# A change to a kernel

A Trainium2 kernel in raw Bass. Each change is traced through the code before it is run; then its result is given, and at the end why.

## The inputs

From the reference program:

~~~python
kernel_name = 'mk_macaron_d2_jaxref_r4_6942e6'
~~~

The reference program's inputs, by name, type and shape:

~~~text
L0_attn_x: float32 [4, 1024, 256]
L0_attn_W_attn: float32 [256, 768]
L0_attn_W_proj: float32 [256, 256]
L0_ffn_ln_g: float32 [256]
L0_ffn_ln_b: float32 [256]
L0_ffn_Wr: float32 [256, 7]
L0_ffn_W1: float32 [7, 256, 1024]
L0_ffn_W3: float32 [7, 256, 1024]
L0_ffn_W2: float32 [7, 1024, 256]
L0_ffn_W1s: float32 [256, 1024]
L0_ffn_W3s: float32 [256, 1024]
L0_ffn_W2s: float32 [1024, 256]
L1_attn_qW: float32 [4, 64, 64]
L1_attn_qb: float32 [4, 64]
L1_attn_kW: float32 [4, 64, 64]
L1_attn_kb: float32 [4, 64]
L1_attn_vW: float32 [4, 64, 64]
L1_attn_vb: float32 [4, 64]
L1_attn_oW: float32 [4, 64, 64]
L1_attn_ob: float32 [4, 64]
L1_attn_J: float32 [256]
L1_ffn_gate_query: float32 [16, 256]
L1_ffn_log_temp: float32 []
L1_ffn_w1: float32 [16, 256, 1024]
L1_ffn_b1: float32 [16, 1024]
L1_ffn_w2: float32 [16, 1024, 256]
L1_ffn_b2: float32 [16, 256]
~~~

## The kernel

This version passes the check below. Parts that the changes do not touch are left out, as marked.

~~~python
import numpy as np
import concourse.bass as bass
from concourse import mybir
from contextlib import ExitStack
F32 = mybir.dt.float32
F32R = mybir.dt.float32r
BF16 = mybir.dt.bfloat16
U32 = mybir.dt.uint32
ALU = mybir.AluOpType
ACT = mybir.ActivationFunctionType
AX = mybir.AxisListType.X
class Tok:
# ... lines 13 to 22 left out
class Lane:
# ... lines 24 to 31 left out
    def __call__(self, fn, *waits):
        t = Tok(self)
        ws = list(flat(waits)) + self.pending
# ... lines 35 to 42 left out
    def dma(self, fn, *waits):
        i = self.dn % len(self.dsems)
        self.dn += 1
        old = self.dlast[i]
        t = Tok(None, self.dsems[i], (old.val if old else 0) + 16)
        ws = list(flat(waits)) + self.pending + ([old] if old else [])
        self.pending = []
        for w in ws:
            w.used = True
        self.dlast[i] = t
        self.q.append((fn, ws, t, 16))
        return t
# ... lines 55 to 78 left out
class Ring:
    def __init__(self, views):
        self.views, self.free, self.turn = views, [[] for _ in views], list(range(len(views)))
    def take(self):
        assert self.turn, "every buffer is held"
        i = self.turn.pop(0)
        return i, self.views[i], self.free[i]
    def give(self, i, *toks):
        self.turn.append(i)
        self.free[i] = list(flat(toks))
def macaron_kernel(nc, A, out, span=(0, 6)):
    ctx = ExitStack()
    with ctx:
        T, NT, D, FF = 4096, 32, 256, 1024
        E0, CAP0 = 7, 732
        at = [16512]
        phase_no = [0]
        def place(name, shape, dt=F32):
            n = int(np.prod(shape[1:])) * (2 if dt == BF16 else 4)
            v = nc.alloc_sbuf_tensor_at(f"{name}_{phase_no[0]}", shape, dt, offset=at[0])
            at[0] += (n + 31) // 32 * 32
            assert at[0] <= 229344, (name, at[0])
            return v
# ... lines 102 to 119 left out
        XN = nc.dram_tensor("xn_scratch", (T, D), F32, kind="Internal").ap()
# ... lines 121 to 145 left out
        def sm(*shape):
            n = int(np.prod(shape))
            off = sm_at[0]
            sm_at[0] += n
            assert sm_at[0] <= 952
            v = SM[:, off:off + n]
            if len(shape) == 1:
                return v
            names = "abcd"[:len(shape)]
            return v.rearrange(f"p ({' '.join(names)}) -> p {' '.join(names)}",
                               **{c: s for c, s in zip(names[1:], shape[1:])})
# ... lines 157 to 160 left out
        def mm(o, l, r, start, stop, *waits):
            return pe(lambda e: e.matmul(o, l, r, start=start, stop=stop, skip_group_check=True), *waits)
        def tr(o, i, *waits):
            k = i.shape[0]
            return pe(lambda e: e.transpose(o, i, IDENT[0:k, 0:k]), *waits)
        def act_f(o, i, f, *waits, bias=0.0, scale=1.0, acc=None):
            return act(lambda e: e.activation(o, i, f, bias=bias, scale=scale, accum_out=acc), *waits)
        def cp(ln, o, i, *waits):
            if ln is act:
                return act(lambda e: e.activation(o, i, ACT.Copy), *waits)
            return ln(lambda e: e.tensor_copy(o, i), *waits)
        def tt(ln, o, a, b, op, *waits):
            return ln(lambda e: e.tensor_tensor(o, a, b, op), *waits)
        def ts(ln, o, a, s1, s2, op0, op1, *waits):
            if s2 is None:
                return ln(lambda e: e.tensor_scalar(o, a, s1, None, op0), *waits)
            return ln(lambda e: e.tensor_scalar(o, a, s1, s2, op0, op1), *waits)
# ... lines 178 to 183 left out
        def mset(ln, o, v, *waits):
            return ln(lambda e: e.memset(o, v), *waits)
# ... lines 186 to 203 left out
        R = sm(NT)
        S1, S2, S3, S4 = sm(8), sm(8), sm(8), sm(8)
        GB = sm(2, 2)
        ROWG, ROWS = sm(64), sm(64)
# ... lines 208 to 223 left out
        def load(dst, src, *waits):
            return sp.dma(lambda e: e.dma_start(dst, src, allow_slow_non_contiguous=True), *waits)
# ... lines 226 to 245 left out
        def stats_steps(g, twice, *waits):
# ... lines 247 to 251 left out
            ta = []
# ... lines 253 to 267 left out
        def normalised(dst, i, *waits):
            return ts(dve, dst, X[:, i, :], MV[:, i, 0:1], R[:, i:i + 1], ALU.subtract, ALU.mult, *waits)
# ... lines 270 to 282 left out
        def sink(bs, psr, ZR, HR, GQT, ET, T3, E3, small, dsts, out_, ln_, *waits):
            nb = len(bs)
            m3, q3, m1, mb, dg, cm = small
            tl, txn = [], []
            ahead = stats_steps(bs[0], False)
            for x, b in enumerate(bs):
# ... lines 289 to 303 left out
                for i in range(10):
                    if i >= 2:
# ... lines 306 to 313 left out
                        if not wide:
                            t = ts(dve, T3[:, x, i - 2], o, ET, None, ALU.mult, None, t, waits)
# ... lines 316 to 390 left out
        def mm3(o, lh, ll, rh, rl, start, stop, *waits):
            mm(o, lh, rh, start, False, *waits)
            mm(o, ll, rh, False, False)
            return mm(o, lh, rl, False, stop)
        def split(h, l, x, ln, *waits):
            t = cp(ln, h, x, *waits)
            t2 = tt(dve, l, x, h.bitcast(F32), ALU.subtract, t)
            return [t, t2]
        def ffn0(first):
# ... lines 400 to 405 left out
            WST = nc.alloc_sbuf_tensor_at(f"WST_{phase_no[0]}", [128, 2, 1536], F32, offset=229344 - 12288)
# ... lines 407 to 420 left out
            WSR = Ring([WST[:, k, :] for k in range(2)])
# ... lines 422 to 426 left out
            def stage(k):
                if k >= len(wseq):
                    return
                e_, jp = wseq[k]
                w1, w3, w2 = ((A["L0_ffn_W1s"], A["L0_ffn_W3s"], A["L0_ffn_W2s"]) if e_ is None else
                              (A["L0_ffn_W1"][e_], A["L0_ffn_W3"][e_], A["L0_ffn_W2"][e_]))
                m, st, wt = WSR.take()
                fs = slice(256 * jp, 256 * jp + 256)
                tl = [load(st[:, 0:512].rearrange("p (c f) -> p c f", c=2), cpf(w1)[:, :, fs], wt),
                      load(st[:, 512:1024].rearrange("p (c f) -> p c f", c=2), cpf(w3)[:, :, fs], wt),
                      load(st[:, 1024:1536].rearrange("p (j d) -> p j d", j=2), cpf(w2)[:, 2 * jp:2 * jp + 2, :], wt)]
                staged[k] = (m, st, tl)
# ... lines 439 to 471 left out
            if first:
                ZR = cut(RT, 1480, 1536)
# ... lines 474 to 483 left out
            def front():
# ... lines 485 to 487 left out
                for g in range(4):
# ... lines 489 to 491 left out
                    for h in range(2 * g, 2 * g + 2):
                        te = []
                        for c in range(2):
# ... lines 495 to 501 left out
                            hs = slice(512 * h, 512 * h + 512)
# ... lines 503 to 510 left out
                    for h in range(2 * g, 2 * g + 2):
                        n, LB, wt = up_ps.take()
                        hs = slice(512 * h, 512 * h + 512)
# ... lines 514 to 543 left out
                n1, PB, wt1 = up_ps.take()
# ... lines 545 to 596 left out
            def transposes(e_, last_shared):
# ... lines 598 to 600 left out
                for h in range(2):
                    for c in range(2):
# ... lines 603 to 610 left out
                        hs = slice(366 * h, 366 * h + 366)
# ... lines 612 to 629 left out
            prev = None
            aux = iter(())
            def down(ui, j, hh, thh, m):
                e_, u = units[ui]
                N, tn = (1024, 128) if e_ is None else (CAP0, 122)
                nt = N // tn
                n, fw, tw = ready[4 * ui + j // 2]
                for k in range(nt):
# ... lines 638 to 640 left out
                    ts_ = slice(tn * k, tn * k + tn)
# ... lines 642 to 668 left out
            for ui, j in steps:
                e_, u = units[ui]
                kw = 4 * ui + j // 2
                if e_ is None:
# ... lines 673 to 675 left out
                    NH = 512
                else:
# ... lines 678 to 680 left out
                    NH = 366
# ... lines 682 to 684 left out
                for h in range(2):
                    hs = slice(NH * h, NH * h + NH)
                    ps = []
                    for y in range(2):
                        n_, pb, wt = up_ps.take()
                        for c in range(2):
                            o_ = 512 * y + 256 * c + 128 * (j % 2)
                            t = mm3(pb[:, 0:NH], fw[:, 0, o_:o_ + 128], fw[:, 1, o_:o_ + 128], rh[c][:, hs],
                                    rl[c][:, hs], c == 0, c == 1, tw, tin, wt)
# ... lines 694 to 701 left out
                    t3 = split(hh[:, 0, hs], hh[:, 1, hs], pr[:, 0:NH], act, t2, wh)
# ... lines 703 to 706 left out
                if prev is not None:
                    down(*prev)
                prev = (ui, j, hh, thh, mh)
                if j % 2 == 0:
                    stage(kw + 2)
                    make(kw + 1)
                if e_ is None:
# ... lines 714 to 719 left out
                    if u == 3 and j == 7:
                        down(*prev)
                        prev = None
# ... lines 723 to 733 left out
            down(*prev)
            barrier()
            GR = Ring([WST[:, k // 6, 256 * (k % 6):256 * (k % 6) + 256] for k in range(12)])
            rows, gate = res["rows"], res["gate"]
            def gather(i, s):
                n, gb_, wt = GR.take()
                t = pool.dma(lambda e: e.indirect_dma_start(
                    out=gb_, out_offset=None, in_=YE,
                    in_offset=bass.IndirectOffsetOnAxis(ap=ROWG.bitcast(U32)[:, NT * s + i:NT * s + i + 1], axis=0)),
                    tye, wt, rows)
# ... lines 744 to 750 left out
            for g in range(4):
                late[g] = lambda g=g: gathers(g)
        def attn0():
            new_phase()
            ln_exp[0] = True
            sm_at[0] = sm_keep
            psum = Ring([bank(i) for i in range(8)])
# ... lines 758 to 764 stand in the diff
            KT, V, LM = place("KT", [128, 2, 1024]), place("V", [128, 8, 256]), place("LM", [128, 4, 64])
            BQ = place("BQ", [128, 2, 8, 64])
            KD, M, NA = (place(n_, [128, 8, 128]) for n_ in ("KD", "M", "NA"))
# ... lines 768 to 779 stand in the diff
            twa = load(WA[:, :, :], cpf(A["L0_attn_W_attn"]))
            twp = load(WP[:, :, :], cpf(A["L0_attn_W_proj"]))
            t = mset(pool, BON[:, :], 0.0)
            t = mset(pool, BON[0:64, 0:64], 1.0, t)
            tc = [mset(pool, BON[64:128, 64:128], 1.0, t)]
            for (v, s) in ((I7, 7.0), (I15, 15.0), (I3, 3.25)):
                tc.append(asel(v[:, :], [[-1, 128]], ALU.not_equal, s, 0, 1, mset(pool, v[:, :], 0.0)))
# ... lines 787 to 797 stand in the diff
            def p4(pb):
                return pb.rearrange("p (k m) -> p k m", m=128)
            def front(b):
                prev = fend[b - 1]
                QT, BK, ZB = QTs[b % 2], BKs[b % 2], ZBs[b % 2]
                pq = [prev, bend[b - 2]]
                tr_ = late_stats(b, False)
                yield
                tz = [normalised(ZB_[:, i, :], 8 * b + i, tr_, prev) for i in range(8)]
                th = []
                for h in range(2):
                    te = []
                    for c in range(2):
                        n, pb, wt = psum.take()
                        for k in range(4):
                            t = tr(pb[:, 128 * k:128 * k + 128], ZB_[:, 4 * h + k, 128 * c:128 * c + 128],
                                   tz[4 * h + k], wt, t_id)
                        t = cp(act, HB[:, c, 512 * h:512 * h + 512], pb, t, prev)
                        psum.give(n, t)
                        te.append(t)
                        yield
                    th.append(te)
                tqk = {}
                for which, dst, base in ((0, QT, 0), (1, KT, 256)):
                    for c in range(2):
                        for h in range(2):
                            n, pb, wt = psum.take()
                            for k in range(2):
                                t = mm(pb, WA[:, k, base + 128 * c:base + 128 * c + 128],
                                       HB[:, k, 512 * h:512 * h + 512], k == 0, k == 1, twa, th[h], wt)
                            t = cp(act, dst[:, c, 512 * h:512 * h + 512], pb, t, pq)
                            psum.give(n, t)
# ... lines 830 to 832 left out
                for which, src, B in ((0, QT, BQ), (1, KT, BK)):
                    for c in range(2):
                        lm = LM[:, 2 * which + c, :]
                        t = red(lm, src[:, c, :].rearrange("p (l s) -> p l s", s=16), ALU.add, tqk[which, c], prev)
                        tb[which, c] = tt(dve, B[:, c], lm.unsqueeze(1).broadcast_to([128, 8, 64]),
                                          MK[:, :].unsqueeze(2).broadcast_to([128, 8, 64]), ALU.mult, t, tc, pq)
                tv = []
                for i in range(8):
                    n, pb, wt = psum.take()
                    for k in range(2):
                        t = mm(pb[:, 0:256], HB[:, k, 128 * i:128 * i + 128], WA[:, k, 512:768],
                               k == 0, k == 1, twa, th[i // 4], wt)
                    t = cp(act, V[:, i, :], pb[:, 0:256], t, prev)
                    psum.give(n, t)
                    tv.append(t)
# ... lines 848 to 850 left out
                for c in range(2):
                    n, pb, wt = psum.take()
                    for k in range(4):
                        q = BQ[:, c, 2 * k:2 * k + 2, :].rearrange("p a b -> p (a b)")
                        kk = BK[:, c, 2 * k:2 * k + 2, :].rearrange("p a b -> p (a b)")
                        t = mm(pb[:, 128 * k:128 * k + 128], q, kk, True, True, tb[0, c], tb[1, c], wt)
                    pv = p4(pb)
                    t1 = cp(dve, KN[0:64, 4 * c:4 * c + 4, :], pv[0:64, :, 0:64], t, prev)
                    t2 = cp(dve, KN[64:128, 4 * c:4 * c + 4, :], pv[64:128, :, 64:128], t, prev)
                    psum.give(n, t1, t2)
                    tkn += [t1, t2]
                yield
                bc = lambda v: v.unsqueeze(2).broadcast_to([128, 8, 64])
# ... lines 864 to 870 left out
                tkd = [cp(dve, KD[0:64, :, 0:64], KN[0:64], tkn, tc, prev),
                       cp(dve, KD[64:128, :, 64:128], KN[64:128], tkn, tc, prev)]
                yield
                n, pb, wt = psum.take()
                t = mm(pb, BON[:, :], KN[:, :, :].rearrange("p a b -> p (a b)"), True, True, tkn, tc, wt)
                t = red(DEN, pb.rearrange("p (a b) -> p a b", b=64), ALU.max, t, prev)
                psum.give(n, t)
                tden = rcp(DEN, DEN, t)
                tkt = []
                for h in range(2):
                    n, pb, wt = psum.take()
                    for k in range(4):
                        t = tr(pb[:, 128 * k:128 * k + 128], KD[:, 4 * h + k, :], tkd, wt)
                    t = cp(act, KTR[:, 4 * h:4 * h + 4, :], p4(pb), t, prev)
                    psum.give(n, t)
# ... lines 886 to 888 left out
                for h in range(2):
                    n, pb, wt = psum.take()
                    for k in range(4):
                        kt = KTR[:, 4 * h + k, :]
                        t = mm(pb[:, 128 * k:128 * k + 128], kt, kt, True, True, tkt[h], wt)
                    tM[h] = tt(dve, M[:, 4 * h:4 * h + 4, :], p4(pb),
                               DEN[:, 4 * h:4 * h + 4].unsqueeze(2).broadcast_to([128, 4, 128]), ALU.mult,
                               t, tden, prev)
                    psum.give(n, tM[h])
                yield
                tF = {}
                def inverse(h):
                    tm = tM[h]
                    hs = slice(4 * h, 4 * h + 4)
                    bi = lambda I: I[:, :].unsqueeze(1).broadcast_to([128, 4, 128])
                    for it in range(6):
                        t = stt(NA[:, hs], M[:, hs], -1.0, bi(I7), ALU.mult, ALU.add, tm, tc, prev)
                        for stage in range(2):
                            n, pb, wt = psum.take()
                            for k in range(4):
                                t2 = mm(pb[:, 128 * k:128 * k + 128], M[:, 4 * h + k, :], NA[:, 4 * h + k, :],
                                        True, True, t, tm, wt)
                            if stage == 0:
                                t = stt(NA[:, hs], p4(pb), -1.0, bi(I15), ALU.mult, ALU.add, t2)
                            else:
                                t = stt(F[:, it, hs], p4(pb), -0.25, bi(I3), ALU.mult, ALU.add, t2, prev)
                            psum.give(n, t)
                            yield
                        tF[it, h] = t
                        if it == 5:
                            return
                        n, pb, wt = psum.take()
                        for k in range(4):
                            t2 = mm(pb[:, 128 * k:128 * k + 128], M[:, 4 * h + k, :], F[:, it, 4 * h + k, :],
                                    True, True, t, tm, wt)
# ... lines 924 to 930 stand in the diff
                    q = BQ[:, c, 2 * (p % 4):2 * (p % 4) + 2, :].rearrange("p a b -> p (a b)")
                    bs = []
                    for h in range(2):
                        n, pb, wt = psum.take()
                        t = mm(pb, q, KT[:, c, 512 * h:512 * h + 512], True, True, tb[0, c], tqk[1, c], wt)
                        bs.append((n, pb, t))
                    tm = [red(NMXH[:, 2 * p + h:2 * p + h + 1], bs[h][1], ALU.max, bs[h][2], prev)
                          for h in range(2)]
                    t = tt(dve, NMX[:, p:p + 1], NMXH[:, 2 * p:2 * p + 1], NMXH[:, 2 * p + 1:2 * p + 2], ALU.max, tm)
                    tn = ts(dve, NMX[:, p:p + 1], NMX[:, p:p + 1], -1.0, None, ALU.mult, None, t)
                    te = []
                    for h in range(2):
                        t = act_f(e0[:, 512 * h:512 * h + 512], bs[h][1], ACT.Exp, tn, we,
                                  bias=NMX[:, p:p + 1], acc=NSH[:, 2 * p + h:2 * p + h + 1])
                        psum.give(bs[h][0], t)
                        te.append(t)
                    yield
                    t = tt(dve, NSUM[:, p:p + 1], NSH[:, 2 * p:2 * p + 1], NSH[:, 2 * p + 1:2 * p + 2], ALU.add, te)
                    ts_ = rcp(NSUM[:, p:p + 1], NSUM[:, p:p + 1], t)
                    n1, nt, wn = NTR.take()
                    tt_ = []
                    for h in range(2):
                        n, pb, wt = psum.take()
                        for k in range(4):
                            t = tr(pb[:, 128 * k:128 * k + 128], e0[:, 512 * h + 128 * k:512 * h + 128 * k + 128],
                                   te, wt)
                        t = cp(act if h else dve, nt[:, 4 * h:4 * h + 4, :], p4(pb), t, wn)
                        psum.give(n, t)
# ... lines 959 to 1003 stand in the diff
            def l_tile(b, i):
                QT, BK, ZB = QTs[b % 2], BKs[b % 2], ZBs[b % 2]
                tqk, tb, tzb = made[b]
                ms, sv, wsv = SR.take()
                my, yy, wyy = YR.take()
                tys = []
                for c in range(2):
                    mx, sm_, ri = (sv[:, k, 8 * c:8 * c + 8] for k in range(3))
                    n, pb, wt = psum.take()
                    t = mm(pb, QT[:, c, 128 * i:128 * i + 128], BK[:, c].rearrange("p a b -> p (a b)"),
                           True, True, tqk[0, c], tb[1, c], wt)
                    pv = pb.rearrange("p (a b) -> p a b", b=64)
                    m, le, wl = LE.take()
                    t = red(mx, pv, ALU.max, t, wsv)
                    t = tt(dve, le[:, :, :], pv, mx.unsqueeze(2).broadcast_to([128, 8, 64]), ALU.subtract, t, wl)
                    psum.give(n, t)
                    te = act_f(le[:, :, :], le[:, :, :], ACT.Exp, t)
# ... lines 1021 to 1057 stand in the diff
                psum.give(n, t)
                tX[gi] = [t]
                yield
            def back(b):
# ... lines 1062 to 1068 stand in the diff
                            live.remove(g_)
                        yield
                bend[b] = [pe.last, dve.last, act.last]
            act(lambda e: e.preload_act_table_set("natural_log_exp_and_others"))
            for _ in front(0):
                pass
            for b in range(4):
                bk = back(b)
                if b < 3:
                    due = 0.0
                    for _ in front(b + 1):
                        due += BSTEP
                        while due >= 1:
                            due -= 1
                            next(bk, None)
                for _ in bk:
                    pass
        def ffn1():
            new_phase()
            ln_exp[0] = True
            sunk = list(sunk_)
            sunk_.clear()
            sm_at[0] = sm_keep
            up_ps = Ring([bank(i) for i in range(6)])
            low = at[0]
            WSR = Ring([place(f"WS{k}", [128, 1024])[:, :] for k in range(3)])
            FWR = Ring([place(f"FW{k}", [128, 2, 1024], F32R)[:, :, :] for k in range(3)])
            XTR = Ring([place(f"XT{k}", [128, 2, 2, 256], F32R)[:, :, :, :] for k in range(2)])
            HHR = Ring([place(f"HH{k}", [128, 2, 512], F32R)[:, :, :] for k in range(2)])
            GLR = Ring([place(f"GL{k}", [128, 512])[:, :] for k in range(2)])
            GRR = Ring([place(f"GR{k}", [128, 256])[:, :] for k in range(6)])
            YER = Ring([place(f"YE{k}", [128, 2, 256])[:, :, :] for k in range(2)])
            high = at[0]
            Y = place("Y", [128, 8, 4, 256])
            ZR = Ring([place(f"ZR{k}", [128, 256])[:, :] for k in range(4)])
            HR = Ring([place(f"HR{k}", [128, 256])[:, :] for k in range(4)])
            TT, EE, A2 = place("TT", [128, 4, 8, 16]), place("EE", [128, 4, 8, 16]), a2_at_top()
# ... lines 1106 to 1110 left out
            IDXF, GTE = place("IDXF", [128, 128]), place("GTE", [128, 128])
            IDU = place("IDU", [128, 64])[:, :].bitcast(U32)
            IDL, IDG, GG = sm(4, 8), sm(2, 16), sm(2, 16)
            ET = sm(1)
# ... lines 1115 to 1121 left out
            def stage(k):
                if k >= NW:
                    return
                e_, jp = k // 4, k % 4
                m, st, wt = WSR.take()
                tl = [load(st[:, 0:512].rearrange("p (c f) -> p c f", c=2),
                           cpf(A["L1_ffn_w1"][e_])[:, :, 256 * jp:256 * jp + 256], wt),
                      load(st[:, 512:1024].rearrange("p (j d) -> p j d", j=2),
                           cpf(A["L1_ffn_w2"][e_])[:, 2 * jp:2 * jp + 2, :], wt)]
                staged[k] = (m, st, tl)
            def make(k):
                if k >= NW:
                    return
                m, st, tl = staged.pop(k)
                n, fw, wt = FWR.take()
                t = split(fw[:, 0, 0:512], fw[:, 1, 0:512], st[:, 0:512], act, tl, wt)
                t2 = split(fw[:, 0, 512:1024], fw[:, 1, 512:1024], st[:, 512:1024], dve, tl, wt)
                WSR.give(m, t, t2)
                ready[k] = (n, fw, t + t2)
            for k in range(3):
                stage(k)
            n, pb, wt = up_ps.take()
            t0 = tr(pb[:, 0:128], GTE[:, :], tb1, wt, t_id)
            tb1 = cp(dve, B1[:, :, :].rearrange("p e j -> p (e j)"), pb[:, 0:128], t0)
            up_ps.give(n, tb1)
            tgt, tet = gate_constants(GQ, GQT[:, :, :], ET, up_ps)
            made = []
            wg = [tgt, tet]
            if sunk:
                gens = [sink((3,), up_ps, ZR, HR, GQT, ET, TT[:, 0:1], EE[:, 0:1], sink_small(1), [A2[:, :, 3, :]],
                             made, act, wg)]
            else:
                gens = [sink((2 * x, 2 * x + 1), up_ps, ZR, HR, GQT, ET, TT[:, 2 * x:2 * x + 2],
                             EE[:, 2 * x:2 * x + 2], sink_small(2), [A2[:, :, 2 * x + y, :] for y in range(2)],
                             made, act, wg) for x in range(2)]
            while gens:
                for g_ in list(gens):
                    if next(g_, "end") == "end":
                        gens.remove(g_)
            made += sunk
            t_aff = [m_[0] for m_ in made]
            txn = [m_[1] for m_ in made]
# ... lines 1164 to 1166 left out
            for h in range(2):
                n, pb, wt = up_ps.take()
                for k in range(4):
                    t2 = tr(pb[0:64, 128 * k:128 * k + 128], A2[:, 4 * h + k].rearrange("p b e -> p (b e)"),
                            t_aff, wt)
                t2 = cp(act, AT[0][0:64, 512 * h:512 * h + 512], pb[0:64, :], t2)
# ... lines 1173 to 1182 left out
            ta = [cp(dve, IDXF[0:64, 64 * x:64 * x + 64], IDU[0:64, :], t1) for x in range(2)]
            tb = cp(dve, GTE[0:64, 64:128], GTE[0:64, 0:64], t)
            n, pb, wt = up_ps.take()
            t1 = tr(pb[:, 0:64], IDXF[0:64, :], ta, wt)
            t2 = tr(pb[:, 64:128], GTE[0:64, :], tb)
            pi = pb[:, 0:64].rearrange("p (c x e) -> p c x e", c=2, x=2)
            pj = pb[:, 0:64].rearrange("p (b k x) -> p b k x", b=4, x=2)
            pg = pb[:, 64:128].rearrange("p (c x e) -> p c x e", c=2, x=2)
            tig, ti, tg = [], [], []
            for x in range(2):
                hs = slice(64 * x, 64 * x + 64)
                tig.append(tt(dve, IDG.bitcast(U32)[hs], pi[hs, :, x, :], BOFF[hs], ALU.add, t1, t2, t_bo))
                ti.append(cp(dve, IDL[hs], pj[hs, :, :, x], t1, t2))
# ... lines 1196 to 1212 stand in the diff
                    GRR.give(n, t)
                    cs = slice(128 * bb, 128 * bb + 128)
                    pv = pb[:, 0:256].rearrange("p (c s) -> p c s", c=2)
                    t = cp(act, xt[:, 0, :, cs], pv, t, wx)
                    t2 = tt(dve, xt[:, 1, :, cs], pv, xt[:, 0, :, cs].bitcast(F32), ALU.subtract, t)
                    up_ps.give(nb, t2)
                    txt += [t, t2]
                    yield
# ... lines 1221 to 1225 left out
            def down(e_, jp, hh, thh, m):
                n, fw, tw = ready[4 * e_ + jp]
                yb = PS[:, 6 + e_ % 2, :]
                for bb in range(2):
                    ys = slice(256 * bb, 256 * bb + 256)
                    for jj in range(2):
                        cs = slice(512 + 256 * jj, 768 + 256 * jj)
                        ms = slice(256 * jj + 128 * bb, 256 * jj + 128 * bb + 128)
                        t = mm3(yb[:, ys], hh[:, 0, ms], hh[:, 1, ms], fw[:, 0, cs], fw[:, 1, cs],
                                jp + bb + jj == 0, False, thh, tw, yfree[e_ % 2] if jp == 0 else None)
                HHR.give(m, t)
                FWR.give(n, t)
                if jp == 3:
                    for bb in range(2):
                        t = mm(yb[:, 256 * bb:256 * bb + 256], ONES[0:1, :], B2[0:1, e_ % 2], False, True, b2s[e_])
                    b2free[e_] = [t]
                    my, ye, wy = YER.take()
                    ty = [ts(dve, ye[:, bb, :], yb[:, 256 * bb:256 * bb + 256], GG[:, bb, e_:e_ + 1], None,
                             ALU.mult, None, t, wy, tg) for bb in range(2)]
                    yfree[e_ % 2] = ty
                    td = []
                    x = e_ % 2
                    for b in range(4):
                        td.append(load(Y[64 * x:64 * x + 64, e_ // 2, b, :], ye[64 * (b % 2):64 * (b % 2) + 64, b // 2, :],
# ... lines 1250 to 1262 stand in the diff
                nb, pb, wt = up_ps.take()
                for jj in range(2):
                    for c in range(2):
                        o_ = 256 * c + 128 * jj
                        t = mm3(pb[:, 256 * jj:256 * jj + 256], fw[:, 0, o_:o_ + 128], fw[:, 1, o_:o_ + 128],
                                xt[:, 0, c, :], xt[:, 1, c, :], c == 0, c == 1, tw, txt, wt)
                if jp == 3:
                    XTR.give(m0, t)
                m, gl, wg = GLR.take()
                tge = []
                for jj in range(2):
                    tge.append(act_f(gl[:, 256 * jj:256 * jj + 256], pb[:, 256 * jj:256 * jj + 256],
                                     ACT.Gelu_apprx_tanh, t, wg, tb1, bias=B1[:, e_, 2 * jp + jj:2 * jp + jj + 1]))
                up_ps.give(nb, tge)
                mh, hh, wh = HHR.take()
                thh = split(hh[:, 0, :], hh[:, 1, :], gl, act, tge, wh)
                GLR.give(m, thh)
                if prev is not None:
                    down(*prev)
                prev = (e_, jp, hh, thh, mh)
                stage(k + 3)
                make(k + 2)
                next(aux, None)
                if jp == 3:
                    for _ in aux:
                        pass
            down(*prev)
            thead = [pe.last, dve.last, act.last, tY[-2:], [t for t in sp.dlast if t]]
            at[0] = low
            SR = Ring([place(f"SS{k}", [128, 512], F32R)[:, :] for k in range(16)])
            YF = Ring([place(f"YF{k}", [128, 2, 8, 256], F32R)[:, :, :, :] for k in range(2)])
            assert at[0] <= high
            cmb = Ring([bank(i) for i in range(6)])
            for b in range(4):
                m, yf, wy = YF.take()
                tyf = split(yf[:, 0], yf[:, 1], Y[:, :, b, :], act, tY, wy, thead)
                for h in range(2):
                    ss = []
                    for ep in range(8):
                        n, s_, wt = SR.take()
                        t = ts(dve, s_, IOT[:, 512 * h:512 * h + 512], IDL[:, b, ep:ep + 1], None, ALU.is_equal, None,
                               wt, t_io, thead, ti)
                        ss.append((n, s_, t))
                    for i2 in range(2):
                        n, pb, wt = cmb.take()
                        for i in range(2):
                            for ep in range(8):
                                for x in range(2):
                                    tk = slice(128 * (2 * i2 + i), 128 * (2 * i2 + i) + 128)
                                    t = mm(pb[:, 256 * i:256 * i + 256], ss[ep][1][:, tk], yf[:, x, ep, :],
# ... lines 1313 to 1318 left out
                    for n, _, _ in ss:
                        SR.give(n, t)
                YF.give(m, t)
        def attn1():
# ... lines 1323 to 1330 left out
            QS = Ring([place(f"QS{k}", [128, 4, 1024], BF16) for k in range(2)])
            KS = Ring([place(f"KS{k}", [128, 4, 1024], BF16) for k in range(2)])
            PR = Ring([place(f"P{k}", [128, 4, 1024]) for k in range(2)])
            Vs = [place(f"V{k}", [128, 8 * 272 + 16]) for k in range(2)]
# ... lines 1335 to 1341 left out
            GQT, ET, small = sm(2, 16), sm(1), sink_small(1)
            ZR = Ring([place("ZR0", [128, 256])[:, :]])
            HR = Ring([place("HR0", [128, 256])[:, :]])
# ... lines 1345 to 1349 left out
            SGN, BQK, BB = sm(2, 4), sm(2, 2, 4), sm(2, 4)
            BVO = place("BVO", [128, 2, 256])
            assert at[0] <= 229344 - 2048, at[0]
            JB, JK = OC[:, 0:256], OC[:, 256:512]
            BTS = [v.rearrange("p (k o) -> p k o", k=4) for v in (OC[:, 512:768], OC[:, 768:1024])]
            CB = sm(1)
            SP_ = Ring([pair(0), pair(2)])
            OP = pair(4)
            misc = Ring([bank(6), bank(7)])
            tw = {}
            WL = {nm: QLs[0][:, :, :].rearrange("p c t -> p (c t)")[:, 256 * k:256 * k + 256].rearrange(
                "p (w o) -> p w o", w=4) for k, nm in enumerate("qkvo")}
            tvp = [mset(pool, Vs[k][:, :], 1.0) for k in range(2)]
# ... lines 1363 to 1369 left out
            def prep(b):
                prev = pend[b - 1]
                V = Vs[b % 2]
                tr_ = late_stats(b, False)
                tz = [normalised(ZB_[:, i, :], 8 * b + i, tr_, prev) for i in range(8)]
                yield
                th = []
                for h in range(2):
                    te = []
# ... lines 1379 to 1468 left out
                def together(*gens):
                    gens = list(gens)
# ... lines 1471 to 1488 left out
            for nm, dst in (("q", WQ), ("k", WKK), ("v", WV)):
# ... lines 1490 to 1492 left out
                for (ci, co), (wi, sg) in QM.items():
                    hs = slice(64 * (ci % 2), 64 * (ci % 2) + 64)
# ... lines 1495 to 1589 left out
            for b, g in order:
                V = Vs[b % 2]
# ... lines 1592 to 1600 left out
                def pv(kt, m, pr, te, h):
# ... lines 1602 to 1609 left out
                for kt in range(8):
                    m, pr, wp = PR.take()
                    te = []
# ... lines 1613 to 1682 left out
def build(nc, arrays, span=(0, 6)):
    A = {}
    for name, a in arrays.items():
        A[name] = nc.dram_tensor(name + "_dram", a.shape, mybir.dt.from_np(a.dtype), kind="ExternalInput").ap()
# ... lines 1687 to 1697 left out
~~~

## The check

Each version is built for the chip and then run in the instruction-level simulator with its race detector on. The run must end, and the outputs must be finite and agree with the reference within bounds. A version can fail by a data race, a semaphore race, a deadlock, NaN or inf, wrong values, a read of memory that it has not written, or a refusal by the build. The simulator fills memory that was never written with NaN and refuses most reads of bytes that still belong to an earlier tile. The race detector takes semaphore waits and drains, with what follows from them, as order. Queue order serves between TensorE's matmuls and transposes, except in the row-tile case below; on another engine it does not order a compute instruction's write after an earlier compute instruction's read, whatever the distance. It also counts as data races, when nothing orders them, two engines on one PSUM bank and 32-partition quadrant, reads included; two matmuls from different row tiles of one tiling mode into one bank and quadrant; and two Pool instructions in which different Q7 cores both read or both write the same 16 partitions, the cores being counted from each operand's start partition. A wait on an engine's compute instruction covers its earlier compute instructions. Most reads of SBUF or PSUM bytes last written under another tensor's name are refused, padding included.

## Change 1, to the kernel above

~~~diff
--- before.py
+++ after.py
@@ -758,7 +758,7 @@
             WA, WP = place("WA", [128, 2, 768]), place("WP", [128, 2, 256])
             BON = place("BON", [128, 128])
             I7, I15, I3 = (place(f"I{k}", [128, 128]) for k in range(3))
-            MK, ZM = place("MK", [128, 8]), place("ZM", [128, 32])
+            MK = place("MK", [128, 8])
             QTs = [place(f"QT{k}", [128, 2, 1024]) for k in range(2)]
             BKs = [place(f"BK{k}", [128, 2, 8, 64]) for k in range(2)]
             ZBs = [place(f"ZB{k}", [128, 8, 32]) for k in range(2)]
@@ -768,12 +768,13 @@
             F = place("F", [128, 6, 8, 128])
             KN, KTR = place("KN", [128, 8, 64]), place("KTR", [128, 8, 128])
             NE = Ring([place(f"NE{k}", [128, 1024]) for k in range(2)])
-            NTR = Ring([place(f"NTR{k}", [128, 8, 128]) for k in range(2)])
-            ZV = place("ZV", [128, 8, 16])
-            LE = Ring([place(f"LE{k}", [128, 8, 64]) for k in range(3)])
-            LT = Ring([place(f"LT{k}", [128, 4, 128]) for k in range(3)])
-            YR = Ring([place(f"YY{k}", [128, 2, 256]) for k in range(3)])
-            SR = Ring([sm(3, 16) for k in range(3)])
+            NTR = Ring([place(f"NTR{k}", [128, 8, 128]) for k in range(4)])
+            ZV = place("ZV", [128, 8, 32])
+            ZTs = [place(f"ZT{k}", [128, 128]) for k in range(2)]
+            LE = Ring([place(f"LE{k}", [128, 8, 64]) for k in range(4)])
+            LT = Ring([place(f"LT{k}", [128, 4, 128]) for k in range(4)])
+            YR = Ring([place(f"YY{k}", [128, 2, 128]) for k in range(4)])
+            SR = Ring([sm(3, 16) for k in range(4)])
             ZB_, HB = place("ZBUF", [128, 8, 256]), place("HB", [128, 2, 1024])
             MX, SUMS, DEN = sm(8), sm(8), sm(8)
             NMX, NSUM, NMXH, NSH = sm(8), sm(8), sm(16), sm(16)
@@ -787,11 +788,9 @@
             t = mset(pool, MK[:, :], 1.0 / 16.0)
             t = asel(MK[:, :], [[-16, 8]], ALU.is_ge, 0.0, 0, 1, t)
             tc.append(asel(MK[:, :], [[16, 8]], ALU.is_ge, 0.0, 15, -1, t))
-            t = mset(pool, ZM[:, :], 0.0)
-            t = mset(pool, ZM[0:64, 0:16], 1.0, t)
-            tc.append(mset(pool, ZM[64:128, 16:32], 1.0, t))
+            tc.append(mset(pool, ZV[:, :, :], 0.0))
             tc.append(mset(pool, KD[:, :, :], 0.0))
-            BSTEP = 1.8
+            BSTEP = 1.2
             fend = {-1: []}
             bend = {-2: [], -1: []}
             made = {}
@@ -924,7 +923,6 @@
                         tm = cp(act, M[:, hs], p4(pb), t2)
                         psum.give(n, tm)
                         yield
-                tzv = []
                 def n_pair(p):
                     c = p // 4
                     n0, e0, we = NE.take()
@@ -959,45 +957,74 @@
                         tt_.append(t)
                     NE.give(n0, tt_, ts_)
                     yield
-                    n, pb, wt = psum.take()
-                    for k in range(8):
-                        t = mm(pb[:, 0:32], nt[:, k, :], V[:, k, 32 * p:32 * p + 32], k == 0, k == 7, tt_, tv, wt)
-                    NTR.give(n1, t)
-                    ta = [ts(dve, ZV[0:64, p, :], pb[0:64, 0:16], NSUM[0:64, p:p + 1], None, ALU.mult, None,
-                             t, ts_, prev),
-                          ts(dve, ZV[64:128, p, :], pb[64:128, 16:32], NSUM[64:128, p:p + 1], None, ALU.mult, None,
-                             t, ts_, prev)]
-                    psum.give(n, ta)
-                    tzv.extend(ta)
-                    yield
+                    quad.append((p, n1, nt, tt_, ts_))
+                zT = {}
                 def n_all():
-                    for p in range(8):
-                        yield from n_pair(p)
+                    for h in range(2):
+                        del quad[:]
+                        for p in range(4 * h, 4 * h + 4):
+                            yield from n_pair(p)
+                        n, pb, wt = psum.take()
+                        for k in range(8):
+                            for j, (p, n1, nt, tt_, ts_) in enumerate(quad):
+                                t = mm(pb[32 * j:32 * j + 32, 0:128], V[:, k, 32 * p:32 * p + 32], nt[:, k, :],
+                                       k == 0, k == 7, tt_, tv, wt)
+                        for p, n1, nt, tt_, ts_ in quad:
+                            NTR.give(n1, t)
+                        t = cp(act, ZTs[h][:, :], pb[:, 0:128], t, prev)
+                        psum.give(n, t)
+                        yield
+                        n, pb, wt = psum.take()
+                        t = tr(pb[:, 0:128], ZTs[h][:, :], t, wt)
+                        hs = slice(4 * h, 4 * h + 4)
+                        pv = pb[:, 0:128].rearrange("p (j m) -> p j m", m=32)
+                        ta = []
+                        for x in range(2):
+                            xs, ms = slice(64 * x, 64 * x + 64), slice(16 * x, 16 * x + 16)
+                            ta.append(tt(dve, ZV[xs, hs, ms], pv[xs, :, ms],
+                                         NSUM[xs, hs].unsqueeze(2).broadcast_to([64, 4, 16]), ALU.mult,
+                                         t, [q_[4] for q_ in quad], tc, prev))
+                        psum.give(n, ta)
+                        zT[h] = ta
+                        yield
+                quad = []
+                tzb = []
+                def apply(h):
+                    t = zT[h]
+                    hs = slice(4 * h, 4 * h + 4)
+                    for it in range(5, -2, -1):
+                        n, pb, wt = psum.take()
+                        for j in range(4):
+                            p = 4 * h + j
+                            rhs = F[:, it, p, :] if it >= 0 else KD[:, p, :]
+                            t2 = mm(pb[32 * j:32 * j + 32, 0:128], ZV[:, p, :], rhs, True, True,
+                                    tF[it, h] if it >= 0 else tkd, t, wt)
+                        t = cp(dve, ZTs[h][:, :], pb[:, 0:128], t2)
+                        psum.give(n, t)
+                        yield
+                        n, pb, wt = psum.take()
+                        t = tr(pb[:, 0:128], ZTs[h][:, :], t, wt)
+                        pv = pb[:, 0:128].rearrange("p (j m) -> p j m", m=32)
+                        if it >= 0:
+                            t = cp(dve, ZV[:, hs, :], pv, t)
+                        else:
+                            t = tt(dve, ZB[:, hs, :], pv, DEN[:, hs].unsqueeze(2).broadcast_to([128, 4, 32]), ALU.mult,
+                                   t, tden, pq)
+                            tzb.append(t)
+                        psum.give(n, t)
+                        yield
                 gens = [inverse(0), inverse(1), n_all()]
                 while gens:
                     for g_ in list(gens):
                         if next(g_, "end") == "end":
                             gens.remove(g_)
                     yield
-                tcur = list(tzv)
-                for it in range(5, -1, -1):
-                    n, pb, wt = psum.take()
-                    for p in range(8):
-                        t = mm(pb[:, 16 * p:16 * p + 16], F[:, it, p, :], ZV[:, p, :], True, True,
-                               tF[it, p // 4], tcur, wt)
-                    t = cp(dve, ZV[:, :, :], pb[:, 0:128].rearrange("p (a b) -> p a b", b=16), t)
-                    psum.give(n, t)
-                    tcur = [t]
+                gens = [apply(0), apply(1)]
+                while gens:
+                    for g_ in list(gens):
+                        if next(g_, "end") == "end":
+                            gens.remove(g_)
                     yield
-                n, pb, wt = psum.take()
-                for p in range(8):
-                    t = mm(pb[:, 16 * p:16 * p + 16], KD[:, p, :], ZV[:, p, :], True, True, tcur, tkd, wt)
-                t = tt(dve, ZV[:, :, :], pb[:, 0:128].rearrange("p (a b) -> p a b", b=16),
-                       DEN.unsqueeze(2).broadcast_to([128, 8, 16]), ALU.mult, t)
-                psum.give(n, t)
-                tzb = [tt(dve, ZB[:, :, 16 * x:16 * x + 16], ZV[:, :, :],
-                          ZM[:, 16 * x:16 * x + 16].unsqueeze(1).broadcast_to([128, 8, 16]), ALU.mult, t, tc, pq)
-                       for x in range(2)]
                 made[b] = (tqk, tb, tzb)
                 fend[b] = [pe.last, dve.last, act.last]
                 yield
@@ -1021,37 +1048,30 @@
                     yield
                     t = red(sm_, le[:, :, :], ALU.add, te, wsv)
                     tri = rcp(ri, sm_, t)
+                    te = tt(dve, le[:, :, :], le[:, :, :], ri.unsqueeze(2).broadcast_to([128, 8, 64]), ALU.mult, tri)
+                    yield
                     n, pb, wt = psum.take()
                     lf = le[:, :, :].rearrange("p a b -> p (a b)")
                     for k in range(4):
                         t = tr(pb[:, 128 * k:128 * k + 128], lf[:, 128 * k:128 * k + 128], te, wt)
-                    LE.give(m, t, tri)
+                    LE.give(m, t)
                     m2, lt, wl2 = LT.take()
                     t = cp(act, lt[:, :, :], p4(pb), t, wl2)
                     psum.give(n, t)
                     yield
                     n, py, wt = psum.take()
                     for k in range(4):
-                        t2 = mm(py[:, 32 * k:32 * k + 32], lt[:, k, :], ZB[:, 4 * c + k, :], True, True, t, tzb, wt)
+                        t2 = mm(py[32 * k:32 * k + 32, 0:128], ZB[:, 4 * c + k, :], lt[:, k, :], True, True,
+                                t, tzb, wt)
                     LT.give(m2, t2)
-                    t = tt(dve, yy[:, 0, 128 * c:128 * c + 128].rearrange("p (a b) -> p a b", b=16),
-                           py[:, 0:128].rearrange("p (a b) -> p a b", b=16),
-                           ri.unsqueeze(2).broadcast_to([128, 8, 16]), ALU.mult, tri, t2, wyy)
+                    t = cp(act if c else dve, yy[:, c, :], py[:, 0:128], t2, wyy)
                     psum.give(n, t)
                     tys.append(t)
-                    if c == 0:
-                        yield
-                SR.give(ms, tys)
-                yield
+                    yield
+                SR.give(ms, te)
                 n, pb, wt = psum.take()
                 for c in range(2):
-                    t = tr(pb[:, 128 * c:128 * c + 128], yy[:, 0, 128 * c:128 * c + 128], tys, wt)
-                t = cp(act, yy[:, 1, :], pb[:, 0:256], t, wyy)
-                psum.give(n, t)
-                yield
-                n, pb, wt = psum.take()
-                for c in range(2):
-                    t2 = mm(pb[:, 0:256], yy[:, 1, 128 * c:128 * c + 128], WP[:, c, :], c == 0, c == 1, t, twp, wt)
+                    t2 = mm(pb[:, 0:256], yy[:, c, :], WP[:, c, :], c == 0, c == 1, tys, twp, wt)
                 YR.give(my, t2)
                 gi = 8 * b + i
                 t = tt(dve, X[:, gi, :], X[:, gi, :], pb[:, 0:256], ALU.add, t2, tX[gi])
@@ -1062,7 +1082,7 @@
                 todo = [l_tile(b, i) for i in range(8)]
                 live = []
                 while todo or live:
-                    while len(live) < 3 and todo:
+                    while len(live) < 4 and todo:
                         live.append(todo.pop(0))
                     for g_ in list(live):
                         if next(g_, "end") == "end":
@@ -1196,17 +1216,24 @@
                 tg.append(ts(dve, GG[hs], pg[hs, :, x, :], 0.5, None, ALU.mult, None, t2))
             up_ps.give(n, tig, ti, tg)
             xin, b2s = {}, {}
+            rows = {}
+            def gather_rows(e_):
+                if e_ >= 16:
+                    return
+                for bb in range(2):
+                    n, gr, wg = GRR.take()
+                    tgr = pool.dma(lambda e, bb=bb, gr=gr: e.indirect_dma_start(
+                        out=gr, out_offset=None, in_=XN,
+                        in_offset=bass.IndirectOffsetOnAxis(ap=IDG.bitcast(U32)[:, bb, e_:e_ + 1], axis=0)),
+                        tig, wg, txn)
+                    rows[e_, bb] = n, gr, tgr
             def inputs(e_):
                 if e_ >= 16:
                     return
                 m0, xt, wx = XTR.take()
                 txt = []
                 for bb in range(2):
-                    n, gr, wg = GRR.take()
-                    tgr = pool.dma(lambda e, bb=bb, gr=gr: e.indirect_dma_start(
-                        out=gr, out_offset=None, in_=XN,
-                        in_offset=bass.IndirectOffsetOnAxis(ap=IDG.bitcast(U32)[:, bb, e_:e_ + 1], axis=0)),
-                        tig, wg, txn)
+                    n, gr, tgr = rows.pop((e_, bb))
                     nb, pb, wt = up_ps.take()
                     for c in range(2):
                         t = tr(pb[:, 128 * c:128 * c + 128], gr[:, 128 * c:128 * c + 128], tgr, wt)
@@ -1250,13 +1277,16 @@
                                        ty))
                     YER.give(my, td)
                     tY.append(td)
+            gather_rows(0)
+            gather_rows(1)
             for _ in inputs(0):
                 pass
             prev = None
             aux = iter(())
             for k in range(NW):
                 e_, jp = k // 4, k % 4
-                if jp == 0:
+                if jp == 1:
+                    gather_rows(e_ + 2)
                     aux = inputs(e_ + 1)
                 m0, xt, txt = xin[e_]
                 n, fw, tw = ready[k]
~~~

### Trace

1. Hunks in order.
 - Places: ZM goes; NTR, LE, LT, YR and SR become rings of 4; YY is [128,2,128]; ZV is [128,8,32]; ZT0/ZT1 are new.
 - Constants: Pool clears ZV instead of building ZM; BSTEP is 1.2.
 - `n_pair` stops after the transposes and queues into `quad`; `n_all` does four column-tiled products, a copy to ZTs, a transpose, and a scaled write to ZV.
 - `apply(h)` replaces the F/KD chain.
 - `l_tile` normalises LE first and writes py transposed at partitions 32k; one transpose goes.
 - `back` keeps 4 tiles live.
 - ffn1 splits `gather_rows` from `inputs` and moves the call from jp 0 to jp 1.

2. Column tiles. `mm(pb[32 * j:32 * j + 32, 0:128], V[:, k, 32 * p:32 * p + 32], nt[:, k, :], k == 0, k == 7` gives out [32,128], K=128, so every matmul uses the full row height and output starts are 0/32/64/96. Does interleaving four open groups in one bank lose partial sums? The Trainium skill's PSUM page states that a first matmul clears bits per bank and 32-partition quadrant. M=32 fills one quadrant exactly, so j=1's start leaves j=0's bits alone. No row tiles differ, and the tensor-engine page allows all four column starts.

3. Value of ZV. V^T nt transposed equals the old nt^T V, with columns 32j+m. `ZV[xs, hs, ms]` takes x=0: partitions 0..63, m 0..15; x=1: 64..127, m 16..31, as the old code did. In `apply`, (ZV^T F)^T = F^T ZV, the old product. Do the off-diagonal zeros survive `cp(dve, ZV[:, hs, :], pv, t)` for the next batch? KD is block diagonal after the Pool memset, so KTR, M, NA and F are too. Output rows m<16 are then zero for columns 64 and above. The zeros persist, and ZM is not needed.

4. Orders on ZV and ZTs. The Pool clear is in `tc`, on which the ZV write waits. In `apply`, the DVE copy to ZTs waits for `t2`, a PE instruction later than the transpose that read ZTs. The ZV rewrite waits for a transpose later than the four matmuls reading ZV. Across batches, `prev` holds pe.last, dve.last and act.last. The halves h=0 and h=1 touch disjoint ZV slots and separate ZTs. These are ordered.

5. Rings. `n_all` for h=0 takes NTR 0..3 through p=0..3, gives all four, then h=1 takes 0..3 again: never five. `quad` is assigned before the generators run and is emptied only at the next h, after its last use. Four live `l_tile`s hold at most one LE, one LT, one YR and one SR each. PSUM banks are given before each yield.

6. `l_tile`. `te = tt(dve, le..., ri...)` waits `tri`, which follows the sum that read le. Transposes wait `te`. `SR.give(ms, te)` names the last DVE reader of ri, and mx and sm_ have DVE readers before it. `yy[:, c, :]` is written by DVE (c=0) and ACT (c=1), both waiting `wyy`; WP's matmuls wait `tys`. ZB^T lt at 32k is features by tokens, exactly what the old transpose produced. No fault here.

7. ffn1. Prologue takes 4 GRR slots, `inputs(0)` gives 2; at k=1 `gather_rows(2)` makes 4 held, then `inputs(1)` gives 2. A middle trip, k=21 (e_=5), holds rows for 6 and 7. At e_=14 and 15 the call returns at once. XTR: xt of e_ is held to jp 3 while `inputs(e_+1)` holds the other, 2 of 2. At jp 3 `for _ in aux` drains, so `xin[e_+1]` exists in time. Closed.

8. Space in attn0, in bytes per partition. WA 6144, WP 2048, BON 512, I 1536, MK 32, QT 16384, BK 8192, ZB 2048: 36896. KT 8192, V 8192, LM 1024, BQ 4096, KD/M/NA 12288: 70688. F 24576, KN 2048, KTR 4096, NE 8192: 109600. NTR 16384, ZV 1024, ZT 1024: 128032. LE 8192, LT 8192, YY 4096: 148512. ZBUF 8192, HB 8192: 164896. The old sum is 11648 less: 153248.

9. What else is live? `at = [16512]`; X is 32 x 256 fp32 = 32768; SM by its assert holds 952 fp32 = 3808; IDENT takes 512. If these sit in the placed range (their lines are left out), attn0 starts no lower than 53600. The old phase ends at 206848 or above, the new one at 218496 or above. Against 229344 this leaves up to 10848, so the assert in `place` need not fire.

10. Is the top of memory free in this phase? `WST` is allocated with `offset=229344 - 12288`, i.e. 217056, and does not go through `place`. After ffn0's barrier, `GR = Ring([WST[:, k // 6, ...] for k in range(12)])` covers all of it, and `late[g] = lambda g=g: gathers(g)` postpones the gathers. attn0's `front(b)` calls `late_stats(b, False)`, by name the consumer; its body is left out. Before the change, 206848 left 10208 bytes for other residents under 217056. Now HB, placed last, reaches at least 218496, overlapping GR slot 0 and part of slot 1 by at least 1440 bytes. More residents only raise the overlap, at most into ZBUF. Moving X or SM elsewhere above 16512 does not help: 164896 + 32768 + 3808 + 512 + 12288 = 214272 exceeds the 212832 available.

11. Does an order save it? The gather is passed only `tye, wt, rows`: `wt` holds the slot's former readers, not HB's. In front(0), ACT writes HB and PE reads `HB[:, k, 128 * i:...]` for V. In front(1), group 1's gathers go to Pool's queue and can start once their GR slots are free, with no wait for those PE reads or that ACT write. With two rows for each of 8 tiles, 16 gathers pass through 12 slots, so slots 0 and 1 are used in every group. The DMA write and HB's accesses are unordered. The alternative symptom, DVE reading a GR slot whose bytes were last written as HB, belongs to the same overlap and comes later than the conflicting writes.

12. Weighing. The tiling, zero pattern, rings and ffn1 prefetch close. The growth of 11648 bytes runs attn0's buffers into WST, still fed by the deferred gathers. The forecast is a data race between a gather's DMA write and HB (or its neighbour) in attn0, with a refused read of another tensor's bytes as second choice. The remaining doubt is in the left-out residents and the `late_stats` body.

Verdict before the run: it fails with a data race (chance of passing: 14 in 100).

### Result

The version failed with a data race.

~~~text
RaceCondition: Single-core race (core 0)
WRITE(HB_2_107) without proper synchronization with prior op WRITE(WST_1_57) that updates d_pool8 to 96, but this WRITE only waited on d_pool8 >= 80. The prior op is SDMA packets on SWDGE queue 0 (qPoolDynamic) engines 0,1,2,3,4,5,6,7,8,9,10,11,12,13,14,15 (#88 on engine 0).
Prior Instruction I-41217 :  PL DMACopy out=[dt.float32@WST_1_57_set:[[3072, 128], [1, 256]]] in=[dt.float32@ye_scratch_set:[[256, 5124], [1, 256]], dt.uint32@SM_0_52_set+192:[[952, 128], [1, 1]], R[Pool_last_index_41215]] queue=qPoolDynamic mode=Copy oob_is_err=True cce_op=AluOpType.bypass single_packet=False ant_dge_precooked=False  update:S[d_pool8]+=16
Current Instruction I-25330 : ACT Activation wait:S[s_pe]>=555 out=[dt.float32@HB_2_107_set+1536:[[2048, 128], [1, 512]]] in=[dt.float32@PS_set+1536:[[4096, 128], [1, 512]], 0, 1, 0] func=ActivationFunctionType.Copy  update:S[s_act]++1
~~~

## Trying a fix

Steps 10 and 11: the gather into WST_1_57, offset 0, lacks order (d_pool8 96 against 80) with ACT's write at HB_2_107+1536. HB must end below 217056. The single-holder `NE` can shed 4096 bytes; the enlarged rings need all their buffers.

~~~diff
--- before.py
+++ after.py
@@ -768,5 +768,5 @@
             F = place("F", [128, 6, 8, 128])
             KN, KTR = place("KN", [128, 8, 64]), place("KTR", [128, 8, 128])
-            NE = Ring([place(f"NE{k}", [128, 1024]) for k in range(2)])
+            NE = Ring([place(f"NE{k}", [128, 1024]) for k in range(1)])
             NTR = Ring([place(f"NTR{k}", [128, 8, 128]) for k in range(4)])
             ZV = place("ZV", [128, 8, 32])
~~~

The ACT write covers HB's last 2048 bytes and meets slot 0, bytes 217056 to 218080, so HB ended below 220128. Without 4096 bytes it ends below 216032, clear of WST. `n_pair` runs one at a time and gives its buffer before the next take, so one NE never runs out; `we` orders the next Exp after the copies that waited for the transposes. A fault hidden in the new column tiles or in ffn1 remains the risk, judged small. Chance of passing: 86 in 100.

The patched version passed the check.

The pass confirms that ending HB below `WST` removes the conflict; the patched version was not run on a chip. The patch cures the fault: gathers and waits stay, and the byte ranges no longer meet. It gives up the second `NE` buffer, so one pair's Exp cannot overlap the previous pair's transposes. The border itself stays unguarded: `place` asserts only 229344, and an assert at 217056 after HB would mend that.

## Why change 1 failed

A buffer that a DMA writes may share bytes with one that compute instructions use only where a completed wait or drain, or what follows from them, separates their uses. The Trainium skill's DMA page says that only the full semaphore increment shows that a DMA's data has landed. Before the change no wait protected these bytes: distance did, since attn0 ended 11648 bytes lower, below `WST`.

A chip would be harmed too: the bytes are shared, so HB or a gathered row can be overwritten (not run).

The trace in hindsight. The forecast was right. Steps 8 to 11 decided it: the growth, the end at 218496 or above, the start of `WST`, and gathers that do not wait for HB. Recounted, these figures and the 1440-byte overlap hold.

Steps 9 to 11 rested on left-out lines: where X, SM and IDENT sit, and the bodies of `late_stats` and `gathers`. The result settles that gathers write `WST` unordered with HB, and that the build accepts the space. The refused read named as second choice was not shown; it would come from the same overlap, which the patched version removes.

To carry over. When a change enlarges buffers of one phase, compare the phase's end with every buffer placed at a fixed offset that deferred work still writes or reads, not only with the allocator's own limit.
